# A change to a kernel

A Trainium2 kernel in raw Bass. Each change is traced through the code before it is run; then its result is given, and at the end why.

## The inputs

From the reference program:

~~~python
kernel_name = 'mk_conv_seq_d4_conv_nchw512_r2_819ffb'
~~~

The reference program's inputs, by name, type and shape:

~~~text
x: float32 [64, 256, 14, 14]
L0_conv_bn1_g: float32 [256]
L0_conv_bn1_b: float32 [256]
L0_conv_bn1_m: float32 [256]
L0_conv_bn1_v: float32 [256]
L0_conv_w_qkv_dw: float32 [256, 1, 3, 3]
L0_conv_w_qkv_pw: float32 [768, 256]
L0_conv_rel_table: float32 [169, 4]
L0_conv_w_out_dw: float32 [256, 1, 3, 3]
L0_conv_w_out_pw: float32 [256, 256]
L0_conv_bn2_g: float32 [256]
L0_conv_bn2_b: float32 [256]
L0_conv_bn2_m: float32 [256]
L0_conv_bn2_v: float32 [256]
L0_conv_w_mlp: float32 [256, 256]
L1_conv_gn_w: float32 [256]
L1_conv_gn_b: float32 [256]
L1_conv_qkv_w: float32 [768, 256]
L1_conv_qkv_b: float32 [768]
L1_conv_proj_w: float32 [256, 256]
L1_conv_proj_b: float32 [256]
L2_conv_norm_w: float32 [256]
L2_conv_norm_b: float32 [256]
L2_conv_qkv_w: float32 [768, 256]
L2_conv_qkv_b: float32 [768]
L2_conv_proj_w: float32 [256, 256]
L2_conv_proj_b: float32 [256]
L3_conv_gamma: float32 [256]
L3_conv_beta: float32 [256]
L3_conv_wq: float32 [256, 256]
L3_conv_bq: float32 [256]
L3_conv_wk: float32 [256, 256]
L3_conv_bk: float32 [256]
L3_conv_wv: float32 [256, 256]
L3_conv_bv: float32 [256]
L3_conv_wo: float32 [256, 256]
L3_conv_bo: float32 [256]
~~~

## The kernel

This version passes the check below. Parts that the changes do not touch are left out, as marked.

~~~python
import numpy as np
import concourse.bass as bass
from concourse import mybir
from contextlib import ExitStack
F32 = mybir.dt.float32
F32R = mybir.dt.float32r
I32 = mybir.dt.int32
ACT = mybir.ActivationFunctionType
ALU = mybir.AluOpType
AX = mybir.AxisListType
IMAGES, CH, SIDE = 64, 256, 14
TOK = SIDE * SIDE
HALF = TOK // 2
PAIRS = IMAGES // 2
KC = CH // 128
N2 = 2 * TOK
PAD = SIDE + 2
EPS = 1e-5
R7 = 7
T7 = R7 * R7
H0, D0 = 4, CH // 4
SCALE0 = D0 ** -0.5
H2, D2 = 8, CH // 8
SCALE2 = D2 ** -0.5
# ... lines 25 to 36 left out
LOAD_RES = 23
# ... lines 38 to 55 stand in the diff
    "dw1": (128, KC, 9), "frac": (128, 6),
    "q0": (128, KC, CH), "k0": (128, KC, CH), "v0": (128, KC, CH), "bias0": (HALF, 8, T7),
# ... lines 58 to 68 left out
W_PARTS = {"kvb1": CH}
W_EARLY = ("k1", "q1", "v1", "vb1_rep", "p1", "q2", "k2", "v2", "vb2", "q3", "k3", "v3", "o3", "vb3", "qb3_rep")
SPLIT = {"kv1": 2 * CH, "q1": CH, "q2": CH, "k2": CH, "v2": CH, "v3": CH + 2, "q3": CH}
def build(nc, a):
    ctx = ExitStack()
    with ctx:
        def sb(name, shape, dt=F32):
            return ctx.enter_context(nc.sbuf_tensor(name, shape, dt))
        def sem(name):
            return ctx.enter_context(nc.semaphore(name))
        class Count:
            def __init__(self, name, per):
                self.sem, self.per = sem(name), per
            def at(self, p, k):
                return p * self.per + k
        class Bank:
            def __init__(self, name, tensor, uses):
                self.t = tensor
                self.before, fills, reads = {}, 0, 0
                self.first = uses[0][0]
                for use, f, r in uses:
                    self.before[use] = (fills, reads, f, r)
                    fills, reads = fills + f, reads + r
                self.filled, self.emptied = Count(name + "_filled", fills), Count(name + "_emptied", reads)
            def full(self, p, use):
                fills, _, f, _ = self.before[use]
                return self.filled.at(p, fills + f)
            def free(self, p, use):
                return self.emptied.at(p, self.before[use][1])
            def read(self, p, use):
                _, reads, _, r = self.before[use]
                return self.emptied.at(p, reads + r)
        def psum(name):
            return ctx.enter_context(nc.psum_tensor(name, [128, 512], F32))
# ... lines 103 to 106 left out
        ws = {name: sb(f"ws_{name}", [128, 2, KC, columns], F32R) for name, columns in SPLIT.items()}
# ... lines 108 to 111 left out
        qb2s = sb("qb2s", [128, KC])
        pb2 = sb("pb2", [128, KC])
        qu3 = sb("qu3", [128, KC])
        ob3 = sb("ob3", [128, KC])
        bqk3 = sb("bqk3", [HALF, 1])
        x_in = sb("x_in", [128, KC, N2])
        with ExitStack() as early:
            for name in W_EARLY:
# ... lines 120 to 126 stand in the diff
        rs_e = sb("rs_e", [128, 2, 6, R7])
        yr = sb("yr", [128, KC, 2, 2, 64])
        q0 = sb("q0", [128, 2, N2])
        k0 = sb("k0", [128, 2, 2, 2 * T7])
        v0 = sb("v0", [128, 2, 2, 128])
        s0 = sb("s0", [HALF, 2, 8, T7])
        m0 = sb("m0", [HALF, 2, 8])
        d0 = sb("d0", [HALF, 2, 8])
        r0 = sb("r0", [HALF, 2, 8])
        p0 = sb("p0", [HALF, 8, 2, 64])
        pt0 = sb("pt0", [128, 2, 2, TOK])
        opad = sb("opad", [128, 2, 2 * PAD, PAD])
        y2 = sb("y2", [128, KC, 2 * PAD, SIDE])
        act0 = sb("act0", [128, KC, N2])
        x1 = sb("x1", [128, KC, N2])
        xn1 = sb("xn1", [128, KC, N2])
        xs1 = sb("xs1", [128, 2, KC, N2], F32R)
# ... lines 144 to 153 left out
        x2 = sb("x2", [128, KC, N2])
        x2b = sb("x2b", [128, KC, N2])
        xn2 = sb("xn2", [128, KC, N2])
        xs2 = sb("xs2", [128, 2, KC, N2], F32R)
# ... lines 158 to 167 stand in the diff
        x3 = sb("x3", [128, KC, N2])
        xn3 = sb("xn3", [128, KC, N2])
        xs3 = sb("xs3", [128, 2, KC, N2], F32R)
# ... lines 171 to 200 left out
        gn = {1: GroupNorm(1), 2: GroupNorm(2), 3: GroupNorm(3)}
        def uses(*names, reads=1):
            return [(name, 1, reads) for name in names]
# ... lines 204 to 220 stand in the diff
        bn_steps = sem("bn_steps")
        fold_filled = sem("fold_filled")
        early_high, early_steps = sem("early_high"), sem("early_steps")
# ... lines 224 to 235 left out
        k_rsum = Count("k_rsum", 4)
        k_scaled = Count("k_scaled", 4)
# ... lines 238 to 244 stand in the diff
        l3_rsum = Count("l3_rsum", 2)
# ... lines 246 to 252 stand in the diff
            with eng.Fori(LAST_LAG + 1, PAIRS - 1) as t:
# ... lines 254 to 256 left out
        def pair_of(t, u, start):
            if start % SLOTS != u:
                return None
            p = t - start // SLOTS
            return p if not isinstance(t, int) or 0 <= p < PAIRS else None
# ... lines 262 to 268 left out
        def has_before(p):
            return not isinstance(p, int) or p > 0
        def of_image(i):
            return slice(i * TOK, (i + 1) * TOK)
        def of_tile(i, tc):
            return slice(i * TOK + tc * HALF, i * TOK + (tc + 1) * HALF)
        def of_chunk(m):
            return slice(128 * m, 128 * (m + 1))
        def conv_images(tile, c):
            return tile[:, c].rearrange("p (i r) n -> p i r n", i=2)[:, :, 0:SIDE, :]
# ... lines 279 to 287 stand in the diff
            def parts(name, k, src, at=0):
                columns = slice(at, at + src.shape[-1])
                return ws[name][:, 0, k, columns], ws[name][:, 1, k, columns], src
            for k in range(KC):
                yield parts("kv1", k, w["k1"][:, k])
                for name in ("q1", "q2", "k2", "v2"):
                    yield parts(name, k, w[name][:, k])
# ... lines 295 to 301 stand in the diff
        FOLDS = 6
# ... lines 303 to 325 left out
                        sp.wait_ge(bank_b.emptied.sem, bank_b.free(p, "pw0"))
# ... lines 327 to 331 left out
                        sp.wait_ge(bank_c.emptied.sem, bank_c.read(p, "out1"))
                        alone()
                        if has_before(p):
                            sp.wait_ge(bank_n.emptied.sem, bank_n.read(p - 1, "proj1"))
# ... lines 336 to 339 left out
                        sp.wait_ge(bank_n.emptied.sem, bank_n.read(p, "proj1"))
# ... lines 341 to 353 left out
        def _(pool):
# ... lines 355 to 384 left out
            def normalized(p, n, bank, src, dst):
                t = gn[n]
                weight, bias = w[f"gn{n}_w"], w[f"gn{n}_b"]
                link = linker(pool, t.steps, p, 0)
                pool.wait_ge(bank.emptied.sem, bank.read(p, "gn"))
                pool.wait_ge(t.done.sem, t.done.at(p, 0))
                link(g.tensor_tensor(t.t[:], t.group[:, 0], t.group[:, 0], ALU.mult))
                link(g.tensor_tensor(t.v[:], t.group[:, 1], t.t[:], ALU.subtract))
                alone()
                link(g.tensor_scalar(t.v[:], t.v[:], 0.0, EPS, ALU.max, ALU.add))
                alone()
                link(g.tensor_scalar(t.half[:], t.v[:], -0.5, None, ALU.mult))
                alone()
                link(g.tensor_scalar(t.y[:].bitcast(I32), t.v[:].bitcast(I32), -0.5, MAGIC, ALU.mult, ALU.add))
                for _ in range(NEWTON):
                    link(g.tensor_tensor(t.t[:], t.y[:], t.y[:], ALU.mult))
                    link(g.tensor_tensor(t.t[:], t.t[:], t.half[:], ALU.mult))
                    alone()
                    link(g.tensor_scalar(t.t[:], t.t[:], 1.5, None, ALU.add))
                    link(g.tensor_tensor(t.y[:], t.y[:], t.t[:], ALU.mult))
                link(g.tensor_tensor(t.scale[:], t.y[:], weight[:], ALU.mult))
                link(g.tensor_tensor(t.t[:], t.group[:, 0], t.scale[:], ALU.mult))
                link(g.tensor_tensor(t.shift[:], bias[:], t.t[:], ALU.subtract))
                for c in range(KC):
                    for i in range(2):
                        j = 2 * c + i
                        alone()
                        g.tensor_scalar(dst[:, c, of_image(i)], src[:, c, of_image(i)], t.scale[:, j:j + 1],
                                        t.shift[:, j:j + 1], ALU.mult, ALU.add).then_inc(t.done.sem, 1)
            def step(t):
                for u in range(SLOTS):
# ... lines 416 to 419 left out
                            pool.wait_ge(bank_a.emptied.sem, bank_a.free(p, "q0"))
# ... lines 421 to 431 left out
                        pool.wait_ge(bank_e.emptied.sem, bank_e.read(p, "v3"))
# ... lines 433 to 438 left out
                    for i in range(2):
                        p = pair_of(t, u, L3_S[i] + 1)
                        if p is not None:
                            pool.wait_ge(l3_rsum.sem, l3_rsum.at(p, i + 1))
                            for tc in range(2):
                                j = 2 * i + tc
                                alone()
# ... lines 446 to 461 stand in the diff
                            resize(p, c)
            run(pool, step)
        @block.scalar
        def _(act):
            s = nc.scalar
            act.wait_ge(weights_in, WEIGHTS)
            for n, (high, low, src) in enumerate(early_sources()):
                if n == PLAIN:
                    act.wait_ge(fold_filled, FOLDS)
                s.copy(high, src).then_inc(early_high, 1)
# ... lines 472 to 499 stand in the diff
                            act.wait_ge(x_loaded.sem, x_loaded.at(p, 16))
                            if has_before(p):
# ... lines 502 to 525 left out
                    for i in range(2):
# ... lines 527 to 535 left out
                        if p is not None:
                            act.wait_ge(bank_a.filled.sem, bank_a.full(p, f"o{i}"))
                            act.wait_ge(conv2_steps.sem, conv2_steps.at(p, 0))
                            for m in range(2):
                                s.copy(opad[:, m, i * PAD + 1:i * PAD + 1 + SIDE, 1:SIDE + 1],
                                       bank_a.t[:, of_image(m)].rearrange("p (r n) -> p r n", r=SIDE)
                                       ).then_inc(bank_a.emptied.sem, 1)
                    for c in range(KC):
                        p = pair_of(t, u, L0_PW[c])
# ... lines 545 to 562 left out
                    for i in range(2):
                        p = pair_of(t, u, L1_CTX[i])
                        if p is not None:
                            act.wait_ge(bank_c.filled.sem, bank_c.full(p, f"ctx{i}"))
                            act.wait_ge(q_rsum.sem, q_rsum.at(p, KC))
# ... lines 568 to 602 stand in the diff
                            act.wait_ge(bank_e.filled.sem, bank_e.full(p, f"v{j}"))
                            s.copy(v3t[:, j], bank_e.t[0:HALF, 0:CH + 1]).then_inc(bank_e.emptied.sem, 1)
# ... lines 605 to 626 left out
        def _(dve):
# ... lines 628 to 648 left out
            for n, (high, low, src) in enumerate(early_sources()):
                dve.wait_ge(early_high, n + 1 if n < PLAIN else PLAIN + FOLDED)
# ... lines 651 to 660 stand in the diff
# ... lines 661 to 671 left out
            def group_means(p, n, bank):
                t = gn[n]
                dve.wait_ge(bank.filled.sem, bank.full(p, "gn"))
                dve.wait_ge(t.steps.sem, t.steps.at(p, 0))
# ... lines 676 to 687 stand in the diff
                            dve.wait_ge(bank_a.filled.sem, bank_a.full(p, f"s{i}"))
# ... lines 689 to 719 left out
                    if p is not None:
                        dve.wait_ge(bank_b.emptied.sem, bank_b.read(p, "mlp1"))
# ... lines 722 to 728 stand in the diff
                            dve.wait_ge(bank_c.filled.sem, bank_c.full(p, f"kv{j}"))
                            v.tensor_tensor(kv[:, j], bank_c.t[0:HALF, :], kvb1[:], ALU.add).then_inc(bank_c.emptied.sem, 1)
# ... lines 731 to 751 left out
                    for c in range(KC):
                        p = pair_of(t, u, L1_OUT[c])
                        if p is not None:
# ... lines 755 to 757 left out
                            v.scalar_tensor_tensor(out=x2[:, c], in0=bank_c.t[:, 0:N2], scalar=w["pb1"][:, c:c + 1],
                                                   in1=xn1[:, c], op0=ALU.add, op1=ALU.add
# ... lines 760 to 766 stand in the diff
                    if p is not None:
                        dve.wait_ge(bank_n.filled.sem, bank_n.full(p, "rt"))
                        v.tensor_copy(rt2[:], bank_n.t[0:H2, 0:N2]).then_inc(bank_n.emptied.sem, 1)
                    for i in range(2):
# ... lines 771 to 777 stand in the diff
                    for c in range(KC):
                        p = pair_of(t, u, L2_PROJ[c])
                        if p is not None:
# ... lines 781 to 784 left out
# ... lines 785 to 791 stand in the diff
                                dve.wait_ge(gn[n].high.sem, gn[n].high.at(p, c + 1))
                                v.tensor_tensor(dst[:, 1, c], src[:, c], dst[:, 0, c], ALU.subtract).then_inc(gn[n].low.sem, 1)
                    p = pair_of(t, u, GN2[0])
                    if p is not None:
                        dve.wait_ge(bank_c.emptied.sem, bank_c.read(p, "out1"))
# ... lines 797 to 810 stand in the diff
                            both = slice(2 * i, 2 * i + 2)
# ... lines 812 to 833 left out
                    for k in range(9):
# ... lines 835 to 841 stand in the diff
                                        dve.wait_ge(bank_a.emptied.sem, bank_a.read(p - 1, "q1"))
# ... lines 843 to 848 left out
                    for k in range(9):
# ... lines 850 to 856 stand in the diff
                                    v.tensor_scalar(dst, window(opad, c, k), tap, None, ALU.mult).then_inc(conv2_steps.sem, 1)
# ... lines 858 to 863 left out
        def _(pe):
            def mm(dst, lhsT, rhs, start, stop):
                return nc.tensor.matmul(dst, lhsT, rhs, start=start, stop=stop)
            def product(dst, lhsT, rhs, ks=KC):
                for k in range(ks):
                    ins = mm(dst, lhsT(k), rhs(k), k == 0, k == ks - 1)
                return ins
            def split_product(dst, lhsT, rhs):
                terms = [(k, a, b) for k in range(KC) for a, b in ((0, 0), (0, 1), (1, 0))]
                for k, a, b in terms:
                    ins = mm(dst, lhsT(a, k), rhs(b, k), (k, a, b) == terms[0], (k, a, b) == terms[-1])
                return ins
            eye = w["eye"]
            pe.wait_ge(weights_in, WEIGHTS)
            for m in range(KC):
                last = product(bank_a.t[:, m * CH:(m + 1) * CH], lambda k: w["v1"][:, k, of_chunk(m)], lambda k: w["p1"][:, k])
            last.then_inc(fold_filled, 1)
            product(ps_b[0:HALF, 0:CH], lambda k: w["vb1_rep"][:, k], lambda k: w["p1"][:, k]).then_inc(fold_filled, 1)
# ... lines 882 to 936 stand in the diff
                            pe.wait_ge(bank_a.emptied.sem, bank_a.free(p, f"q{c}"))
# ... lines 938 to 985 left out
                                pe.wait_ge(bank_n.emptied.sem, bank_n.free(p - 2, "rt"))
# ... lines 987 to 1003 left out
                                          lambda b, k: ws["kv1"][:, b, k]).then_inc(bank_c.filled.sem, 1)
# ... lines 1005 to 1027 left out
                    for c in range(KC):
# ... lines 1029 to 1059 stand in the diff
                        pe.wait_ge(bank_n.emptied.sem, bank_n.free(p, "rt"))
# ... lines 1061 to 1065 left out
                    for i in range(2):
                        p = pair_of(t, u, L2_REP[i])
                        if p is not None:
                            pe.wait_ge(bank_n.emptied.sem, bank_n.free(p, f"rep{i}"))
                            for c in range(KC):
                                last = mm(bank_n.t[:, of_image(c)], w["heads"][:, c], rt2[:, of_image(i)], True, True)
                            last.then_inc(bank_n.filled.sem, 1)
                    for c in range(KC):
                        p = pair_of(t, u, L2_PROJ[c])
                        if p is not None:
                            pe.wait_ge(bank_n.emptied.sem, bank_n.free(p, f"proj{c}"))
                            product(bank_n.t[:, 0:N2], lambda k: w["p2"][:, k, of_chunk(c)], lambda k: a2[:, :, k]
                                    ).then_inc(bank_n.filled.sem, 1)
                    for j in range(4):
                        p = pair_of(t, u, L3_V[j])
                        if p is not None:
# ... lines 1082 to 1084 left out
                                          lambda b, k: ws["v3"][:, b, k]).then_inc(bank_e.filled.sem, 1)
# ... lines 1086 to 1128 left out
    at = np.linspace(0.0, SIDE - 1, R7, dtype=np.float32)[:6]
# ... lines 1130 to 1140 left out
    at = (r[:, None] - kr[None] + R7 - 1) * side + (c[:, None] - kc[None] + R7 - 1)
# ... lines 1142 to 1176 left out
~~~

## The check

Each version is built for the chip and then run in the instruction-level simulator with its race detector on. The run must end, and the outputs must be finite and agree with the reference within bounds. A version can fail by a data race, a semaphore race, a deadlock, NaN or inf, wrong values, a read of memory that it has not written, or a refusal by the build. The simulator fills memory that was never written with NaN and refuses most reads of bytes that still belong to an earlier tile.

## Change 1, to the kernel above

~~~diff
--- before.py
+++ after.py
@@ -38,18 +38,20 @@
 CONV2 = (25, 26, 26, 27, 28, 29, 29, 30, 30)
 L0_PW, L0_MLP = (31, 32), (34, 35)
 GN1 = (35, 36, 36, 39)
-L1_KV, L1_Q, L1_CTX, L1_OUT = (40, 41, 42, 43), (44, 45), (46, 47), (48, 49)
-GN2 = (49, 50, 50, 52)
-HOP = 62
-L2_QK = ((53, 54), (57, 58))
-L2_V = (55, 60)
-ATT = 55
+L1_KV, L1_Q, L1_CTX, L1_OUT = (40, 41, 41, 42), (43, 43), (44, 45), (46, 47)
+GN2 = (47, 48, 48, 51)
+HOP = 60
+L2_QK = ((52, 52), (54, 54))
+L2_V = (53, 55)
+ATT = 53
 UNITS = 2 * H2
-L2_RDEN, L2_RT, L2_REP, L2_PROJ = ATT + UNITS, 71, (72, 73), (73, 74)
-GN3 = (76, 77, 77, 79)
-HOP_OUT = 77
-L3_V, L3_Q, L3_S, L3_T, L3_O = (81, 82, 83, 84), (85, 86), (87, 88), (89, 90), (91, 92)
-STORE = 91
+HG = 4
+GROUPS = UNITS // HG
+L2_RDEN, L2_RT, L2_REP, L2_PROJ = 67, 69, (70, 71), (72, 73)
+GN3 = (73, 74, 74, 77)
+HOP_OUT = 75
+L3_V, L3_Q, L3_S, L3_T, L3_O = (78, 79, 80, 81), (82, 83), (84, 85), (86, 87), (88, 89)
+STORE = 89
 LAST_LAG = STORE // SLOTS
 W_SHAPES = {
     "bn_g": (128, 4), "bn_b": (128, 4), "bn_m": (128, 4), "bn_v": (128, 4),
@@ -120,7 +122,6 @@
                 w[name] = early.enter_context(nc.sbuf_tensor("w_" + name, list(W_SHAPES[name]), F32))
         x_res = sb("x_res", [128, KC, N2])
         xpad = sb("xpad", [128, KC, 2 * PAD, PAD])
-        CR = 2 * PAD - 2
         y1 = sb("y1", [128, KC, 2 * PAD, SIDE])
         rs_d = sb("rs_d", [128, 2 * SIDE, 6])
         rs_x = sb("rs_x", [128, 2 * SIDE, R7])
@@ -158,10 +159,10 @@
         q2 = sb("q2", [128, KC, N2])
         k2 = sb("k2", [128, KC, N2])
         v2 = sb("v2", [HALF, 2, 2, CH])
-        nm2 = sb("nm2", [HALF, 2, 2])
-        e2 = sb("e2", [HALF, 2, 2, TOK])
+        nm2 = sb("nm2", [HALF, HG, 2])
+        e2 = sb("e2", [HALF, HG, 2, TOK])
         den2 = sb("den2", [HALF, 4, H2])
-        pt2 = sb("pt2", [HALF, 2, 2, TOK])
+        pt2 = sb("pt2", [HALF, HG, 2, TOK])
         a2 = sb("a2", [128, 2, KC, TOK])
         rden2 = sb("rden2", [HALF, 4, H2])
         rt2 = sb("rt2", [H2, 2 * TOK])
@@ -204,17 +205,18 @@
         ps_b = psum("ps_b")
         bank_a = Bank("l0_attention", psum("ps_a"), [
             *uses("q0", "q1"), *uses("k", "v", reads=2), *uses("s0", "s1", "t0", "t1"), *uses("o0", "o1", reads=2)])
-        bank_b = Bank("l0_tail", ps_b, uses("pw0", "pw1", "mlp0", "mlp1"))
-        bank_n = Bank("l2_tail", ps_b, uses("rt", "rep0", "rep1", "proj0", "proj1"))
-        bank_c = Bank("l1_main", psum("ps_c"), [
-            *uses("gn", "kv0", "kv1", "kv2", "kv3"), *uses("q0", "q1", "ctx0", "ctx1", reads=2), *uses("out0", "out1")])
-        bank_d = Bank("l2_head", psum("ps_d"), uses("gn", "q0", "k0", "v0", "q1", "k1", "v1"))
+        bank_b = Bank("l0_tail", ps_b, uses("pw0", "pw1", "mlp0", "mlp1", "gn"))
+        bank_n = Bank("l2_tail", ps_b, uses("rt", "rep0", "rep1", "proj0", "proj1", "gn"))
+        bank_c = Bank("l1_and_l2_head", psum("ps_c"), [
+            *uses("kv0", "kv1", "kv2", "kv3"), *uses("q0", "q1", "ctx0", "ctx1", reads=2), *uses("out0", "out1"),
+            *uses("gn", "hq0", "hk0", "hv0", "hq1", "hk1", "hv1")])
         bank_e = Bank("l3_main", psum("ps_e"), [
-            *uses("gn", "v0", "v1", "v2", "v3", "q0", "q1"), *uses("s0", "s1", reads=2), *uses("t0", "t1"),
+            *uses("v0", "v1", "v2", "v3", "q0", "q1"), *uses("s0", "s1", reads=2), *uses("t0", "t1"),
             *uses("o0", "o1", reads=2)])
-        bank_s = Bank("l2_scores", psum("ps_s"), uses(*range(UNITS), reads=2))
-        bank_t = Bank("l2_turned", psum("ps_t"), uses(*range(UNITS)))
-        bank_o = Bank("l2_heads_out", psum("ps_o"), [(0, H2, 1), (1, H2, 1)])
+        ps_s = ctx.enter_context(nc.psum_tensor("ps_s", [128, HG, 512], F32))
+        bank_s = [Bank(f"l2_head{j}", ps_s[:, j], [
+            use for g in range(GROUPS) for use in (
+                (("s", g), 1, 2), (("t", g), 1, 1), *([(("o", g), 1, 1)] if j == 0 else []))]) for j in range(HG)]
         weights_in = sem("weights_in")
         consts_set = sem("consts_set")
         sp_held, pool_held, dve_held = sem("sp_held"), sem("pool_held"), sem("dve_held")
@@ -238,7 +240,7 @@
         q_less_steps = Count("q_less_steps", KC * 2)
         q_rsum = Count("q_rsum", KC)
         hop_done, out_ready = Count("hop_done", 16), Count("out_ready", 16)
-        max2_done = Count("max2_done", UNITS)
+        max2_done = Count("max2_done", UNITS // 2)
         rden_done = Count("rden_done", 1)
         l3_less_steps = Count("l3_less_steps", 2 * 3)
         r_ready = Count("r_ready", 2)
@@ -246,7 +248,7 @@
         p3_done = Count("p3_done", 4)
         stored = Count("stored", 16)
         block = ctx.enter_context(nc.Block())
-        splits = ((1, GN1, bank_c, xn1, xs1), (2, GN2, bank_d, xn2, xs2), (3, GN3, bank_e, xn3, xs3))
+        splits = ((1, GN1, bank_c, "q1", xn1, xs1), (2, GN2, bank_c, "hv1", xn2, xs2), (3, GN3, bank_e, "q1", xn3, xs3))
         def run(eng, step):
             for t in range(-1, LAST_LAG + 1):
                 step(t)
@@ -279,9 +281,9 @@
         def inside(tile, c):
             return tile[:, c].rearrange("p (i r) n -> p i r n", i=2)[:, :, 1:SIDE + 1, 1:SIDE + 1]
         def window(tile, c, k):
-            return tile[:, c, k // 3:k // 3 + CR, k % 3:k % 3 + SIDE]
+            return tile[:, c].rearrange("p (i r) n -> p i r n", i=2)[:, :, k // 3:k // 3 + SIDE, k % 3:k % 3 + SIDE]
         def turned(n):
-            return pt2[:, n % 2].rearrange("p c n -> p (c n)")
+            return pt2[:, n % HG].rearrange("p c n -> p (c n)")
         def of_fold(k):
             return slice(k * CH, (k + 1) * CH)
         def early_sources():
@@ -295,7 +297,7 @@
             for k in range(KC):
                 yield parts("kv1", k, bank_a.t[:, of_fold(k)], CH)
                 yield parts("q3", k, bank_c.t[:, of_fold(k)])
-                yield parts("v3", k, (bank_d, bank_e)[k].t[:, 0:CH + 2])
+                yield parts("v3", k, (bank_s[1], bank_e)[k].t[:, 0:CH + 2])
         WEIGHTS = 16 * len(W_SHAPES)
         CONSTS = 6
         BN_STEPS = 3 + 3 * NEWTON + 3 + 1
@@ -446,16 +448,18 @@
                                 g.tensor_scalar(e3[:, j], e3[:, j], r3[:, j:j + 1], None, ALU.mult).then_inc(p3_done.sem, 1)
                     p = pair_of(t, u, GN1[2])
                     if p is not None:
-                        pool.wait_ge(bank_c.emptied.sem, bank_c.free(p, "gn"))
-                        normalized(p, 1, bank_c, x1, xn1)
+                        if has_before(p):
+                            pool.wait_ge(bank_c.emptied.sem, bank_c.read(p - 1, "out1"))
+                        normalized(p, 1, bank_b, x1, xn1)
                     p = pair_of(t, u, GN2[2])
                     if p is not None:
                         pool.wait_ge(gn[2].low.sem, gn[2].low.at(p, 0))
-                        normalized(p, 2, bank_d, x2, xn2)
+                        normalized(p, 2, bank_c, x2, xn2)
                     p = pair_of(t, u, GN3[2])
                     if p is not None:
-                        pool.wait_ge(bank_e.emptied.sem, bank_e.free(p, "gn"))
-                        normalized(p, 3, bank_e, x3, xn3)
+                        if has_before(p):
+                            pool.wait_ge(bank_e.filled.sem, bank_e.full(p - 1, "s1"))
+                        normalized(p, 3, bank_n, x3, xn3)
                     for c in range(KC):
                         p = pair_of(t, u, RESIZE[c])
                         if p is not None:
@@ -472,28 +476,40 @@
             act.wait_ge(early_steps, EARLY_STEPS)
             act.wait_ge(bn_steps, BN_STEPS)
             act.wait_ge(consts_set, CONSTS)
+            def exp2(p, g, j):
+                i, h = g // 2, HG * (g % 2) + j
+                act.wait_ge(max2_done.sem, max2_done.at(p, 2 * g + j // 2 + 1))
+                for tc in range(2):
+                    s.activation(e2[:, j, tc], bank_s[j].t[0:HALF, of_image(tc)], ACT.Exp, bias=nm2[:, j, tc:tc + 1],
+                                 accum_out=den2[:, 2 * i + tc, h:h + 1]).then_inc(bank_s[j].emptied.sem, 1)
+            def turned2(p, g, j):
+                act.wait_ge(bank_s[j].filled.sem, bank_s[j].full(p, ("t", g)))
+                s.copy(turned(j), bank_s[j].t[0:HALF, 0:N2]).then_inc(bank_s[j].emptied.sem, 1)
             def step(t):
                 for u in range(SLOTS):
-                    for n in range(UNITS):
-                        p = pair_of(t, u, ATT + n + 1)
-                        if p is not None:
-                            act.wait_ge(bank_t.filled.sem, bank_t.full(p, n))
-                            if n > 1 or has_before(p):
-                                act.wait_ge(bank_o.filled.sem, bank_o.filled.at(p, n - 1))
-                            s.copy(turned(n), bank_t.t[0:HALF, 0:N2]).then_inc(bank_t.emptied.sem, 1)
-                    for n in range(UNITS):
-                        p = pair_of(t, u, ATT + n)
-                        if p is not None:
-                            i, h = n // H2, n % H2
-                            act.wait_ge(max2_done.sem, max2_done.at(p, n + 1))
-                            if n or has_before(p):
-                                act.wait_ge(bank_t.filled.sem, bank_t.filled.at(p, n - 1))
-                            if h == 0:
+                    for g in range(GROUPS):
+                        start = ATT + HG * g
+                        p = pair_of(t, u, start)
+                        if p is not None:
+                            if g % 2 == 0:
                                 act.wait_ge(rden_done.sem, rden_done.at(p, 0))
-                            for tc in range(2):
-                                s.activation(e2[:, n % 2, tc], bank_s.t[0:HALF, of_image(tc)], ACT.Exp,
-                                             bias=nm2[:, n % 2, tc:tc + 1], accum_out=den2[:, 2 * i + tc, h:h + 1]
-                                             ).then_inc(bank_s.emptied.sem, 1)
+                            exp2(p, g, 0)
+                            exp2(p, g, 1)
+                        p = pair_of(t, u, start + 1)
+                        if p is not None:
+                            exp2(p, g, 2)
+                            turned2(p, g, 0)
+                            exp2(p, g, 3)
+                            turned2(p, g, 1)
+                        p = pair_of(t, u, start + 2)
+                        if p is not None:
+                            turned2(p, g, 2)
+                            turned2(p, g, 3)
+                        p = pair_of(t, u, start + 3)
+                        if p is not None:
+                            act.wait_ge(bank_s[0].filled.sem, bank_s[0].full(p, ("o", g)))
+                            act.wait_ge(bank_n.emptied.sem, bank_n.free(p, "rt"))
+                            s.copy(a2[:, g // 2, g % 2], bank_s[0].t[:, 0:TOK]).then_inc(bank_s[0].emptied.sem, 1)
                     for c in range(KC):
                         p = pair_of(t, u, BN1[c])
                         if p is not None:
@@ -568,35 +584,30 @@
                             for c in range(KC):
                                 s.activation(cx[:, i, c], bank_c.t[:, c * CH:(c + 1) * CH], ACT.Copy,
                                              scale=rq[:, c, i:i + 1]).then_inc(bank_c.emptied.sem, 1)
-                    for n, stage, bank, src, dst in splits:
+                    for n, stage, bank, ends, src, dst in splits:
                         p = pair_of(t, u, stage[3])
                         if p is not None:
-                            act.wait_ge(bank.emptied.sem, bank.free(p, bank.first))
+                            if has_before(p):
+                                act.wait_ge(bank.filled.sem, bank.full(p - 1, ends))
                             for c in range(KC):
                                 act.wait_ge(gn[n].done.sem, gn[n].done.at(p, 2 * (c + 1)))
                                 s.copy(dst[:, 0, c], src[:, c]).then_inc(gn[n].high.sem, 1)
                     for c in range(KC):
                         p = pair_of(t, u, L2_QK[c][0])
                         if p is not None:
-                            act.wait_ge(bank_d.filled.sem, bank_d.full(p, f"q{c}"))
-                            s.activation(q2[:, c], bank_d.t[:, 0:N2], ACT.Identity, bias=qb2s[:, c:c + 1], scale=SCALE2
-                                         ).then_inc(bank_d.emptied.sem, 1)
+                            act.wait_ge(bank_c.filled.sem, bank_c.full(p, f"hq{c}"))
+                            s.activation(q2[:, c], bank_c.t[:, 0:N2], ACT.Identity, bias=qb2s[:, c:c + 1], scale=SCALE2
+                                         ).then_inc(bank_c.emptied.sem, 1)
                         p = pair_of(t, u, L2_QK[c][1])
                         if p is not None:
-                            act.wait_ge(bank_d.filled.sem, bank_d.full(p, f"k{c}"))
-                            s.activation(k2[:, c], bank_d.t[:, 0:N2], ACT.Identity, bias=w["kb2"][:, c:c + 1]
-                                         ).then_inc(bank_d.emptied.sem, 1)
+                            act.wait_ge(bank_c.filled.sem, bank_c.full(p, f"hk{c}"))
+                            s.activation(k2[:, c], bank_c.t[:, 0:N2], ACT.Identity, bias=w["kb2"][:, c:c + 1]
+                                         ).then_inc(bank_c.emptied.sem, 1)
                     for i in range(2):
                         p = pair_of(t, u, L2_V[i])
                         if p is not None:
-                            act.wait_ge(bank_d.filled.sem, bank_d.full(p, f"v{i}"))
-                            s.copy(v2[:, i].rearrange("p c n -> p (c n)"), bank_d.t[0:HALF, :]).then_inc(bank_d.emptied.sem, 1)
-                    for i in range(2):
-                        p = pair_of(t, u, ATT + H2 * (i + 1) + 1)
-                        if p is not None:
-                            act.wait_ge(bank_o.filled.sem, bank_o.full(p, i))
-                            act.wait_ge(bank_n.emptied.sem, bank_n.free(p, "rt"))
-                            s.copy(a2[:, i].rearrange("p c n -> p (c n)"), bank_o.t[:, 0:N2]).then_inc(bank_o.emptied.sem, 1)
+                            act.wait_ge(bank_c.filled.sem, bank_c.full(p, f"hv{i}"))
+                            s.copy(v2[:, i].rearrange("p c n -> p (c n)"), bank_c.t[0:HALF, :]).then_inc(bank_c.emptied.sem, 1)
                     for j in range(4):
                         p = pair_of(t, u, L3_V[j])
                         if p is not None:
@@ -651,10 +662,10 @@
                 v.tensor_tensor(low, src, high, ALU.subtract).then_inc(early_steps, 1)
             dve.wait_ge(fold_filled, FOLDS)
             v.tensor_copy(kvb1[:, CH:2 * CH], ps_b[0:HALF, 0:CH]).then_inc(early_steps, 1)
-            v.tensor_tensor(pb2[:], bank_s.t[:, 0:KC], w["pb2"][:], ALU.add).then_inc(early_steps, 1)
-            v.tensor_copy(qu3[:], bank_s.t[:, 2:2 + KC]).then_inc(early_steps, 1)
-            v.tensor_tensor(ob3[:], bank_s.t[:, 4:4 + KC], w["ob3"][:], ALU.add).then_inc(early_steps, 1)
-            v.tensor_copy(bqk3[:], bank_s.t[0:HALF, 6:7]).then_inc(early_steps, 1)
+            v.tensor_tensor(pb2[:], bank_s[0].t[:, 0:KC], w["pb2"][:], ALU.add).then_inc(early_steps, 1)
+            v.tensor_copy(qu3[:], bank_s[0].t[:, 2:2 + KC]).then_inc(early_steps, 1)
+            v.tensor_tensor(ob3[:], bank_s[0].t[:, 4:4 + KC], w["ob3"][:], ALU.add).then_inc(early_steps, 1)
+            v.tensor_copy(bqk3[:], bank_s[0].t[0:HALF, 6:7]).then_inc(early_steps, 1)
             dve.wait_ge(early_steps, EARLY_STEPS)
             def group_stats(p, n, src):
                 t = gn[n]
@@ -676,12 +687,16 @@
                 v.tensor_copy(t.group[:], bank.t[:, 0:8].rearrange("p (a b) -> p a b", a=2)).then_inc(bank.emptied.sem, 1)
             def step(t):
                 for u in range(SLOTS):
-                    for n in range(UNITS):
-                        p = pair_of(t, u, ATT + n)
-                        if p is not None:
-                            dve.wait_ge(bank_s.filled.sem, bank_s.full(p, n))
-                            v.tensor_reduce(out=nm2[:, n % 2], in_=bank_s.t[0:HALF, 0:N2].rearrange("p (c n) -> p c n", c=2),
-                                            axis=AX.X, op=ALU.max, negate=True).then_inc(max2_done.sem, 1)
+                    for g in range(GROUPS):
+                        p = pair_of(t, u, ATT + HG * g)
+                        if p is not None:
+                            for m in range(2):
+                                two = slice(2 * m, 2 * m + 2)
+                                for bank in bank_s[two]:
+                                    dve.wait_ge(bank.filled.sem, bank.full(p, ("s", g)))
+                                v.tensor_reduce(out=nm2[:, two],
+                                                in_=ps_s[0:HALF, two, 0:N2].rearrange("p b (c n) -> p b c n", c=2),
+                                                axis=AX.X, op=ALU.max, negate=True).then_inc(max2_done.sem, 1)
                     for i in range(2):
                         p = pair_of(t, u, L0_S[i])
                         if p is not None:
@@ -722,7 +737,7 @@
                         group_stats(p, 1, x1)
                     p = pair_of(t, u, GN1[1])
                     if p is not None:
-                        group_means(p, 1, bank_c)
+                        group_means(p, 1, bank_b)
                     for j in range(4):
                         p = pair_of(t, u, L1_KV[j])
                         if p is not None:
@@ -760,7 +775,8 @@
                                                    ).then_inc(bank_c.emptied.sem, 1)
                     p = pair_of(t, u, L2_RDEN)
                     if p is not None:
-                        dve.wait_ge(bank_s.emptied.sem, bank_s.read(p, UNITS - 1))
+                        for bank in bank_s:
+                            dve.wait_ge(bank.emptied.sem, bank.read(p, ("s", GROUPS - 1)))
                         dve.wait_ge(bank_n.filled.sem, bank_n.filled.at(p, 0))
                         v.reciprocal(rden2[:], den2[:]).then_inc(rden_done.sem, 1)
                     p = pair_of(t, u, L2_RT)
@@ -771,7 +787,7 @@
                         p = pair_of(t, u, L2_REP[i])
                         if p is not None:
                             dve.wait_ge(bank_n.filled.sem, bank_n.full(p, f"rep{i}"))
-                            dve.wait_ge(bank_o.emptied.sem, bank_o.emptied.at(p, i + 1))
+                            dve.wait_ge(bank_s[0].emptied.sem, bank_s[0].read(p, ("o", 2 * i + 1)))
                             v.tensor_tensor(a2[:, i].rearrange("p c n -> p (c n)"), bank_n.t[:, 0:N2],
                                             a2[:, i].rearrange("p c n -> p (c n)"), ALU.mult
                                             ).then_inc(bank_n.emptied.sem, 1)
@@ -785,7 +801,7 @@
                             v.scalar_tensor_tensor(out=x3[:, c], in0=bank_n.t[:, 0:N2], scalar=pb2[:, c:c + 1],
                                                    in1=x2b[:, c], op0=ALU.add, op1=ALU.add
                                                    ).then_inc(bank_n.emptied.sem, 1)
-                    for n, stage, _, src, dst in splits:
+                    for n, stage, _, _, src, dst in splits:
                         p = pair_of(t, u, stage[3])
                         if p is not None:
                             for c in range(KC):
@@ -797,14 +813,14 @@
                         group_stats(p, 2, x2)
                     p = pair_of(t, u, GN2[1])
                     if p is not None:
-                        group_means(p, 2, bank_d)
+                        group_means(p, 2, bank_c)
                     p = pair_of(t, u, GN3[0])
                     if p is not None:
                         dve.wait_ge(bank_n.emptied.sem, bank_n.read(p, "proj1"))
                         group_stats(p, 3, x3)
                     p = pair_of(t, u, GN3[1])
                     if p is not None:
-                        group_means(p, 3, bank_e)
+                        group_means(p, 3, bank_n)
                     for i in range(2):
                         p = pair_of(t, u, L3_S[i])
                         if p is not None:
@@ -835,7 +851,7 @@
                         p = pair_of(t, u, CONV1[k])
                         if p is not None:
                             for c in range(KC):
-                                dst, tap = y1[:, c, 0:CR], w["dw1"][:, c, k:k + 1]
+                                dst, tap = conv_images(y1, c), w["dw1"][:, c, k:k + 1]
                                 if k == 0:
                                     dve.wait_ge(bn1_done.sem, bn1_done.at(p, c + 1))
                                     if has_before(p):
@@ -850,7 +866,7 @@
                         p = pair_of(t, u, CONV2[k])
                         if p is not None:
                             for c in range(KC):
-                                dst, tap = y2[:, c, 0:CR], w["dw2"][:, c, k:k + 1]
+                                dst, tap = conv_images(y2, c), w["dw2"][:, c, k:k + 1]
                                 if k == 0:
                                     dve.wait_ge(bank_a.emptied.sem, bank_a.read(p, "o1"))
                                     dve.wait_ge(bank_b.emptied.sem, bank_b.free(p, "pw0"))
@@ -882,55 +898,64 @@
             for m in range(KC):
                 last = product(bank_c.t[:, m * CH:(m + 1) * CH], lambda k: w["q3"][:, k, of_chunk(m)], lambda k: w["k3"][:, k])
             last.then_inc(fold_filled, 1)
-            for m, t in enumerate((bank_d.t, bank_e.t)):
+            for m, t in enumerate((bank_s[1].t, bank_e.t)):
                 product(t[:, 0:CH], lambda k: w["v3"][:, k, of_chunk(m)], lambda k: w["o3"][:, k])
                 product(t[:, CH:CH + 2], lambda k: w["q3"][:, k, of_chunk(m)],
                         lambda k: w["kb3"][:, k:k + 1].broadcast_to([128, 2])).then_inc(fold_filled, 1)
             for m in range(KC):
-                product(bank_s.t[:, m:m + 1], lambda k: w["p2"][:, k, of_chunk(m)], lambda k: w["vb2"][:, k:k + 1])
-                product(bank_s.t[:, 2 + m:3 + m], lambda k: w["k3"][:, k, of_chunk(m)], lambda k: w["qb3"][:, k:k + 1])
-                product(bank_s.t[:, 4 + m:5 + m], lambda k: w["o3"][:, k, of_chunk(m)], lambda k: w["vb3"][:, k:k + 1])
-            product(bank_s.t[0:HALF, 6:7], lambda k: w["qb3_rep"][:, k], lambda k: w["kb3"][:, k:k + 1]).then_inc(fold_filled, 1)
+                product(bank_s[0].t[:, m:m + 1], lambda k: w["p2"][:, k, of_chunk(m)], lambda k: w["vb2"][:, k:k + 1])
+                product(bank_s[0].t[:, 2 + m:3 + m], lambda k: w["k3"][:, k, of_chunk(m)], lambda k: w["qb3"][:, k:k + 1])
+                product(bank_s[0].t[:, 4 + m:5 + m], lambda k: w["o3"][:, k, of_chunk(m)], lambda k: w["vb3"][:, k:k + 1])
+            product(bank_s[0].t[0:HALF, 6:7], lambda k: w["qb3_rep"][:, k], lambda k: w["kb3"][:, k:k + 1]).then_inc(fold_filled, 1)
             pe.wait_ge(early_steps, EARLY_STEPS)
             pe.wait_ge(consts_set, CONSTS)
-            def scores2(p, n):
-                i, c, r = n // H2, (n % H2) // 4, 32 * (n % 4)
-                pe.wait_ge(bank_s.emptied.sem, bank_s.free(p, n))
-                if n == 0:
-                    pe.wait_ge(bank_d.emptied.sem, bank_d.read(p, "k0"))
-                if n == 4:
-                    pe.wait_ge(bank_d.emptied.sem, bank_d.read(p, "k1"))
+            def scores2(p, g):
+                i, c = g // 2, g % 2
+                for bank in bank_s:
+                    pe.wait_ge(bank.emptied.sem, bank.free(p, ("s", g)))
+                if g < 2:
+                    pe.wait_ge(bank_c.emptied.sem, bank_c.read(p, f"hk{c}"))
                 for tc in range(2):
-                    last = mm(bank_s.t[0:HALF, of_image(tc)], q2[r:r + 32, c, of_tile(i, tc)],
-                              k2[r:r + 32, c, of_image(i)], True, True)
-                last.then_inc(bank_s.filled.sem, 1)
-            def turn2(p, n):
-                pe.wait_ge(bank_t.emptied.sem, bank_t.free(p, n))
-                pe.wait_ge(bank_s.emptied.sem, bank_s.read(p, n))
+                    for j, bank in enumerate(bank_s):
+                        head = slice(32 * j, 32 * j + 32)
+                        ins = mm(bank.t[0:HALF, of_image(tc)], q2[head, c, of_tile(i, tc)], k2[head, c, of_image(i)],
+                                 True, True)
+                        if tc == 1:
+                            ins.then_inc(bank.filled.sem, 1)
+            def turn2(p, g, j):
+                bank = bank_s[j]
+                pe.wait_ge(bank.emptied.sem, bank.read(p, ("s", g)))
                 for tc in range(2):
                     for sc in range(2):
-                        last = nc.tensor.transpose(bank_t.t[0:HALF, of_tile(sc, tc)],
-                                                   e2[:, n % 2, tc, sc * HALF:(sc + 1) * HALF], eye[0:HALF, 0:HALF])
-                last.then_inc(bank_t.filled.sem, 1)
-            def values2(p, n):
-                i, h = n // H2, n % H2
-                c, r = h // 4, 32 * (h % 4)
-                if h == 0:
-                    pe.wait_ge(bank_o.emptied.sem, bank_o.free(p, i))
-                    pe.wait_ge(bank_d.emptied.sem, bank_d.read(p, f"v{i}"))
-                pe.wait_ge(bank_t.emptied.sem, bank_t.read(p, n))
-                product(bank_o.t[r:r + 32, of_image(c)], lambda sc: v2[:, i, sc, 32 * h:32 * h + 32],
-                        lambda sc: pt2[:, n % 2, sc]).then_inc(bank_o.filled.sem, 1)
+                        last = nc.tensor.transpose(bank.t[0:HALF, of_tile(sc, tc)],
+                                                   e2[:, j, tc, sc * HALF:(sc + 1) * HALF], eye[0:HALF, 0:HALF])
+                last.then_inc(bank.filled.sem, 1)
+            def values2(p, g):
+                i, c = g // 2, g % 2
+                if c == 0:
+                    pe.wait_ge(bank_c.emptied.sem, bank_c.read(p, f"hv{i}"))
+                for bank in bank_s:
+                    pe.wait_ge(bank.emptied.sem, bank.read(p, ("t", g)))
+                for sc in range(2):
+                    for j in range(HG):
+                        h = HG * c + j
+                        last = mm(bank_s[0].t[32 * j:32 * j + 32, 0:TOK], v2[:, i, sc, 32 * h:32 * h + 32], pt2[:, j, sc],
+                                  sc == 0, sc == 1)
+                last.then_inc(bank_s[0].filled.sem, 1)
             def step(t):
                 for u in range(SLOTS):
-                    for n in range(UNITS):
-                        p = pair_of(t, u, ATT + n + 1)
-                        if p is not None:
-                            turn2(p, n)
-                    for n in range(UNITS):
-                        p = pair_of(t, u, ATT + n)
-                        if p is not None:
-                            scores2(p, n)
+                    for g in range(GROUPS):
+                        start = ATT + HG * g
+                        for j in range(HG):
+                            p = pair_of(t, u, start + 1 + j // 2)
+                            if p is not None:
+                                turn2(p, g, j)
+                        p = pair_of(t, u, start + 3)
+                        if p is not None:
+                            values2(p, g)
+                        p = pair_of(t, u, start)
+                        if p is not None:
+                            scores2(p, g)
                     for c in range(KC):
                         p = pair_of(t, u, L0_Q[c])
                         if p is not None:
@@ -1029,31 +1054,27 @@
                         for name, start in zip(("q", "k"), L2_QK[c]):
                             p = pair_of(t, u, start)
                             if p is not None:
-                                pe.wait_ge(bank_d.emptied.sem, bank_d.free(p, f"{name}{c}"))
+                                pe.wait_ge(bank_c.emptied.sem, bank_c.free(p, f"h{name}{c}"))
                                 pe.wait_ge(gn[2].low.sem, gn[2].low.at(p, KC))
-                                split_product(bank_d.t[:, 0:N2], lambda a, k: ws[f"{name}2"][:, a, k, of_chunk(c)],
-                                              lambda b, k: xs2[:, b, k]).then_inc(bank_d.filled.sem, 1)
+                                split_product(bank_c.t[:, 0:N2], lambda a, k: ws[f"{name}2"][:, a, k, of_chunk(c)],
+                                              lambda b, k: xs2[:, b, k]).then_inc(bank_c.filled.sem, 1)
                     for i in range(2):
                         p = pair_of(t, u, L2_V[i])
                         if p is not None:
-                            pe.wait_ge(bank_d.emptied.sem, bank_d.free(p, f"v{i}"))
+                            pe.wait_ge(bank_c.emptied.sem, bank_c.free(p, f"hv{i}"))
                             for tc in range(2):
-                                last = split_product(bank_d.t[0:HALF, tc * CH:(tc + 1) * CH],
+                                last = split_product(bank_c.t[0:HALF, tc * CH:(tc + 1) * CH],
                                                      lambda a, k: xs2[:, a, k, of_tile(i, tc)],
                                                      lambda b, k: ws["v2"][:, b, k])
-                            last.then_inc(bank_d.filled.sem, 1)
-                    for n, stage, bank, group in ((1, GN1, bank_c, "group32"), (2, GN2, bank_d, "group8"),
-                                                  (3, GN3, bank_e, "group8")):
+                            last.then_inc(bank_c.filled.sem, 1)
+                    for n, stage, bank, group in ((1, GN1, bank_b, "group32"), (2, GN2, bank_c, "group8"),
+                                                  (3, GN3, bank_n, "group8")):
                         p = pair_of(t, u, stage[1])
                         if p is not None:
                             pe.wait_ge(bank.emptied.sem, bank.free(p, "gn"))
                             pe.wait_ge(gn[n].stats_ready.sem, gn[n].stats_ready.at(p, 1))
                             mm(bank.t[:, 0:8], w[group][:], gn[n].mine[:].rearrange("p a b -> p (a b)"), True, True
                                ).then_inc(bank.filled.sem, 1)
-                    for n in range(UNITS):
-                        p = pair_of(t, u, ATT + n + 2)
-                        if p is not None:
-                            values2(p, n)
                     p = pair_of(t, u, L2_RT)
                     if p is not None:
                         pe.wait_ge(bank_b.emptied.sem, bank_b.free(min(p + 3, PAIRS) if isinstance(p, int) else p + 3, "pw0"))
~~~

### Trace

1. The diff in order:
 - Stage table: L1, L2 and L3 stages move. `ATT` goes 55 to 53, with `HG = 4`, `GROUPS = 4`. `L2_RT` is 69, `L2_REP` (70, 71), `L2_PROJ` (72, 73), `GN3` (73, 74, 74, 77), `STORE` 89.
 - `CR` removed. `nm2`, `e2`, `pt2` get 4 head entries.
 - Banks: `bank_b` and `bank_n`, both on `ps_b`, each gain a "gn" use. `bank_c` absorbs `bank_d`. `bank_e` loses "gn". `ps_s` has four banks with uses s, t, and o on bank 0.
 - `max2_done` is 8 per pair. `splits` gains a use name.
 - `window` becomes a per-image view. `turned` indexes `n % HG`. The `v3` fold source moves to `bank_s[1]`.
 - Pool: new waits before `normalized`. ACT: `exp2`, `turned2`, and a head copy into `a2`. Splits wait on fills.
 - DVE: paired-bank maximum, denominators, replication wait, group means on new banks, convs without `CR`.
 - PE: grouped scores, turns and values. Level-2 projections on `bank_c`. Group norm matmuls on b, c, n.

2. PSUM space. `ps_a`, `ps_b`, `ps_c`, `ps_e` and four banks of `ps_s` make 8 banks of 2 KiB, exactly the partition's 16 KiB. The old kernel used a, b, c, d, e, s, t, o, also 8. This closes. SBUF growth is 2 x 2 x 196 x 4 = 3136 B for each of `e2` and `pt2`, plus 16 B for `nm2`. The total cannot be formed because other allocations are left out.

3. Operand shapes. The maximum reads `ps_s[0:98, two, 0:392]` as [98, 2, 2, 196] and writes `nm2[:, two]`, [98, 2, 2]. VectorE may read PSUM, and the input is one tensor. `window` becomes [128, 2, 14, 14], the shape of `conv_images(y1, c)`. Image 1 starts at row 16 in both, and only the unused rows 14 and 15 lose their writes. The remaining taps are left out.

4. Could the next maximum overwrite `nm2` while an exp still reads it? The reduce for group g waits for `bank.full(p, ("s", g))`. PE issues those scores after `bank.free(p, ("s", g))`, which counts the two exps of g-1 on that bank. Closed for both banks of a pair. `max2_done.at(p, 2 * g + j // 2 + 1)` gives 1, 1, 2, 2 for g=0 and 7, 7, 8, 8 for g=3, matching 8 per pair.

5. Counts on `bank_s[0]`. Per group: s has 1 fill and 2 reads, t has 1 and 1, o has 1 and 1. Totals are 12 fills and 16 reads. For g=1, `free(p, ("s", 1))` = 16p + 4, so the fourth read of group 0, the copy of ("o", 0), must have completed. All these reads are ACT increments, so no foreign increment can supply it.

6. SLOTS is on a left-out line, so its bounds need deriving. In the passing code, scores of successive units share one bank in order, at slots 55 to 70. The next pair's unit 0 is at 55 + SLOTS. With SLOTS of 15, unit 0 of the next pair would stand before unit 15 in the same slot's loop, against the bank order. So SLOTS is at least 16. `bank_e` ran 77 to 92 with its next "gn" fill at 77 + SLOTS, consistent with 16. Steps 7 and 8 use 16, then step 9 tests other values.

7. The head copy. ACT at `start + 3`, which is slot 56 for g=0, executes:
 `act.wait_ge(bank_s[0].filled.sem, bank_s[0].full(p, ("o", g)))`
 `act.wait_ge(bank_n.emptied.sem, bank_n.free(p, "rt"))`
 followed by the copy that increments `bank_s[0].emptied`.
 `bank_n` now has 6 reads per pair: rt, rep0, rep1, proj0, proj1, gn. `free(p, "rt")` is `emptied.at(p, 0)` = 6p. For p=0 this is 0 and passes. For p=1 it is 6, so all of pair 0's reads are required, including the DVE read of gn in `group_means(p, 3, bank_n)`. When can that happen?
 - Pair 1, slot 56: 56 // 16 = 3, so t=4, u=8.
 - Pair 0, proj1 at 73: t=4, u=9.
 - Pair 0, gn matmul at `GN3[1]` = 74: t=4, u=10.
 ACT waiting two slots ahead is harmless only if PE and DVE can reach those slots without it.

8. Can PE reach u=10 of t=4? At t=4, u=9 the g=1 group starts at `ATT + HG` = 57 and p = 4 - 3 = 1, so PE calls `scores2(1, 1)`. That waits for `bank_s[0].emptied` at 16 + 4 = 20. The increment that makes 20 is the ("o", 0) copy of pair 1, which ACT holds behind `bank_n.emptied >= 6`. Count 6 needs the gn fill that PE issues at u=10. Even proj1 of pair 0, at u=9, stands after the group loop in the PE body, so `bank_n.emptied` cannot pass 4. PE waits in program order; nothing else fills `bank_n`, and nothing else empties ("o", 0). The cycle is PE `scores2(1, 1)` -> ACT copy -> DVE reads of proj1 and gn -> PE matmuls behind `scores2(1, 1)`.

9. Does another SLOTS value avoid it? Pair p-1's gn matmul is at 74 - SLOTS in pair p's frame and must precede 57, so SLOTS would have to be 18 or more. But the RT step at 69 waits for `bank_b.free(p + 3, "pw0")`, which now needs pair p+2's gn use at 2 x SLOTS + 36. That is 70 for 17 and 72 for 18, both after slot 69 on the same PE queue. Every value of 16 or more blocks, by one cycle or the other. The old copy ran at slots 64 and 72, well after old proj1 at 74 - 16 = 58, so the same wait was harmless there.

10. Remaining places. `bank_c` with 16 slots runs kv0 at 40 through hv1 at 55, with the next kv0 at 56, in use order. The PE order of kv3, q0, q1 within slot 43 is in left-out lines. The split waits use `full(p - 1, ...)`, and hv1 or q1 is the last PE reader of `xs2` or `xs3`, which looks sound. `values2` interleaves four heads over distinct 32-partition quadrants of `bank_s[0]`. The Trainium skill's PSUM page measures the zero region as bank by written quadrant, so each head's start leaves the others' bits alone.

11. Weighing: no earlier race or build fault is visible. The circular wait arises in the unrolled prologue at t=4 on every schedule, because it rests on program order and exact counts. The expected first failure is a hang.

Verdict before the run: it deadlocks (chance of passing: 4 in 100).

### Result

The version was refused by the build.

~~~text
AssertionError: scalar_tensor_tensor: in0 lowers to [[1024, 128], [256, 2], [16, 14], [1, 14]], which has 3 free dimensions of more than one element; the compiler back end takes at most two besides the partition dimension (contiguous dimensions merge: slice or rearrange the operand so that they do, or issue one scalar_tensor_tensor per outer index) (the compiler back end: "ScalarTensorTensor instruction requires 2D or 3D inputs")
  line 637, in build: @block.vector
  line 878, in _: run(dve, step)
  line 254, in run: step(t)
  line 863, in step: v.scalar_tensor_tensor(out=dst, in0=window(xpad, c, k), scalar=tap, in1=dst,
~~~

## Trying a fix

The message refuses `scalar_tensor_tensor` at line 863. Its `in0`, `window(xpad, c, k)`, lowers to `[[1024, 128], [256, 2], [16, 14], [1, 14]]`. The first pair is the partition dimension: KC * 2 * PAD * PAD = 1024 elements per row, 128 partitions. The other three are two images 16 * 16 = 256 elements apart, 14 rows 16 apart, and 14 columns. A row uses 14 of its 16 columns, and an image 14 of its 16 rows, so no two of them merge, and three exceed the limit of two. The changed return of `window` sets this off. Step 3 compared shapes only. The repair needs a window with two free dimensions: 30 consecutive rows by 14 columns. `CR` supplies that, and both `dst` operands must take the same 30 rows. `window(opad, c, k)` has the same slip and is mended by the same return. Splitting by image would likely touch the left-out taps.

~~~diff
--- before.py
+++ after.py
@@ -123,4 +123,5 @@
         x_res = sb("x_res", [128, KC, N2])
         xpad = sb("xpad", [128, KC, 2 * PAD, PAD])
+        CR = 2 * PAD - 2
         y1 = sb("y1", [128, KC, 2 * PAD, SIDE])
         rs_d = sb("rs_d", [128, 2 * SIDE, 6])
@@ -282,5 +283,5 @@
             return tile[:, c].rearrange("p (i r) n -> p i r n", i=2)[:, :, 1:SIDE + 1, 1:SIDE + 1]
         def window(tile, c, k):
-            return tile[:, c].rearrange("p (i r) n -> p i r n", i=2)[:, :, k // 3:k // 3 + SIDE, k % 3:k % 3 + SIDE]
+            return tile[:, c, k // 3:k // 3 + CR, k % 3:k % 3 + SIDE]
         def turned(n):
             return pt2[:, n % HG].rearrange("p c n -> p (c n)")
@@ -852,5 +853,5 @@
                         if p is not None:
                             for c in range(KC):
-                                dst, tap = conv_images(y1, c), w["dw1"][:, c, k:k + 1]
+                                dst, tap = y1[:, c, 0:CR], w["dw1"][:, c, k:k + 1]
                                 if k == 0:
                                     dve.wait_ge(bn1_done.sem, bn1_done.at(p, c + 1))
@@ -867,5 +868,5 @@
                         if p is not None:
                             for c in range(KC):
-                                dst, tap = conv_images(y2, c), w["dw2"][:, c, k:k + 1]
+                                dst, tap = y2[:, c, 0:CR], w["dw2"][:, c, k:k + 1]
                                 if k == 0:
                                     dve.wait_ge(bank_a.emptied.sem, bank_a.read(p, "o1"))
~~~

The windows span rows k // 3 to k // 3 + 30, at most row 32, and lower to 30 rows by 14 columns, as in the passing kernel. No space or count changes, so this refusal should go. The refusal came before any run, so the circular wait of steps 7 and 8, between `scores2(1, 1)`, the head copy and the last uses of `bank_n`, is untouched. It most likely shows next as a deadlock. Chance of passing: 4 in 100.

The patched version deadlocked.

~~~text
DeadlockException: Deadlock detected!
simulate(): machine quiescent with 6 timeline(s) still parked — deadlock:
  Core 0: ACT waits for DVE, DVE waits for PE, PE waits for ACT.
  The program has branches, so an instruction said to be still to come may never run.
  Core 0: ACT is stuck at I-2929 (TensorCopy, kernel.py:513): l2_tail_emptied (Sem123) is 4 and must be >= 6. DVE I-5202 (TensorScalarPtr, kernel.py:802) would add 1, but comes 12 instructions after I-5182, where DVE is stuck; 43 more instructions would add to it.
  Core 0: DVE is stuck at I-5182 (EventSemaphore, just before kernel.py:698): l2_head0_filled (Sem128) is 15 and must be >= 16. PE I-8181 (Matmult, kernel.py:883) would add 1, but comes 6 instructions after I-8175, where PE is stuck; 80 more instructions would add to it.
[cut]
~~~

### A second try, on top of the first

The first fault is gone: the version builds, and the deadlock that the refusal hid now shows, as steps 7 and 8 found. ACT holds pair 1's first head copy until `l2_tail_emptied` is 6; it is 4: rt, rep0, rep1, proj0 of pair 0. Proj1's DVE read would add the fifth, but DVE waits for the 16th fill of `l2_head0_filled`: pair 1's group-1 scores after 12 + 3 fills. PE, in slot 57, wants that copy before those scores, and issues proj1 only later there. The cut hides PE's own line. The change moved the copy to `start + 3` = 56 and `L2_PROJ` to (72, 73), which is 56 and 57 in the next pair's frame. The repair must end proj1 before the copy and count only to proj1, the last reader of `a2`, since gn stands at 58. A second `a2` would cost unconfirmed SBUF.

~~~diff
--- before.py
+++ after.py
@@ -48,5 +48,5 @@
 HG = 4
 GROUPS = UNITS // HG
-L2_RDEN, L2_RT, L2_REP, L2_PROJ = 67, 69, (70, 71), (72, 73)
+L2_RDEN, L2_RT, L2_REP, L2_PROJ = 67, 69, (70, 71), (71, 71)
 GN3 = (73, 74, 74, 77)
 HOP_OUT = 75
@@ -510,5 +510,6 @@
                         if p is not None:
                             act.wait_ge(bank_s[0].filled.sem, bank_s[0].full(p, ("o", g)))
-                            act.wait_ge(bank_n.emptied.sem, bank_n.free(p, "rt"))
+                            if has_before(p):
+                                act.wait_ge(bank_n.emptied.sem, bank_n.read(p - 1, "proj1"))
                             s.copy(a2[:, g // 2, g % 2], bank_s[0].t[:, 0:TOK]).then_inc(bank_s[0].emptied.sem, 1)
                     for c in range(KC):
~~~

Both projections now stand at 71, slot 55 of the next pair, one before its copy at 56. PE and DVE run rep1, proj0, proj1 there in bank order. For pair 1 the copy waits for 5, not 6; the gn read that it leaves uncounted is ordered after proj1's. No space changes. Left-out waits for `x3` or in slot 71, and faults the deadlock hid, are the risk; the printed order favours a pass. Chance of passing: 66 in 100.

The patched version passed the check.

The run confirms that the patched version builds and ends with no circular wait; it was not run on a chip. Both faults are cured for the check. The per-image windows are given up, and `proj0` and `proj1` now share slot 71. With the one `a2`, an earlier `proj1` and the shorter wait are both needed: with `proj1` in slot 57 it stands behind `scores2(1, 1)`, and with the longer wait the group norm at 58 does. Neither edit was run alone. The second try asked for too much in saying that `proj1` must end before the copy's slot. The cycle requires only that `proj1` and DVE's read of it be reachable ahead of `scores2(1, 1)` in slot 57 and of the maximum that waits for those scores, and slot 56 was not tried. The first try's remark on the taps, and the last forecast's on `x3` waits, concern left-out lines.

## Why change 1 failed

The build's limit on `scalar_tensor_tensor` applies to the free dimensions that remain after contiguous ones merge. The passing kernel kept to it by one run of `CR` = 30 rows across both images. The unused rows between them were computed too.

The second rule is one of program order. Where one engine holds an increment behind a wait, every event that the wait counts must be reachable without that increment. PE issues in order, so a use of `bank_n` that stands behind `scores2(1, 1)` cannot release the copy that `scores2(1, 1)` needs. Before the change the copies stood at slots 64 and 72, after the previous pair's last projection at 58. `a2` needs only that this projection be finished. The wait for `free(p, "rt")` came to include the group norm's read as well once `bank_n` gained that use.

On a chip. The build refuses this version, so no program exists and nothing reaches a chip.

The trace in hindsight. Step 3 went wrong. It stopped at equal shapes and never wrote out the strides or counted the free dimensions left after merging. It left the later taps unexamined because their lines are left out. Taps after the first must multiply a window and add it to `dst`, so an instruction with two tensor inputs was to be expected, and the removal of `CR` pointed there. Step 11's "no earlier race or build fault is visible" fell with it. Step 10 also misplaces `kv3`: `L1_KV` puts it at slot 42, and only `q0` and `q1` share slot 43. That slip does not bear on either fault.

Steps 7 and 8 found a real deadlock, and the run after the first try bore out their engines and counts, 4 against 6. The refusal hid it, because a build fault comes before any execution. The verdict named the second fault of the version instead of the first.

To carry over. When a change turns one long run of a padded tile into a per-image view, write its [step, count] pairs, merge the contiguous ones, and compare the free dimensions left with the limit of every instruction that takes the view, `scalar_tensor_tensor` at two in this case. Equal shapes do not show that a padded operand merges as its unpadded partner does. When a stage moves or a bank gains a use, recount each wait on that bank and check that the engines can reach every event it counts, each in its own program order, without an increment that is held behind that wait.
